# A change to a kernel

A Trainium2 kernel in raw Bass. Each change is traced through the code before it is run; then its result is given, and at the end why.

## The inputs

From the reference program:

~~~python
kernel_name = 'mk_xattn_ffn_d2_seqx_r4_27e445'
~~~

The reference program's inputs, by name, type and shape:

~~~text
x: float32 [4, 512, 256]
ctx_1024: float32 [4, 1601, 256]
mask_Bx1xSxS2_ik1: int32 [4, 1, 512, 1601]
L0_xattn_Wq: float32 [256, 256]
L0_xattn_bq: float32 [256]
L0_xattn_Wk: float32 [256, 256]
L0_xattn_bk: float32 [256]
L0_xattn_Wv: float32 [256, 256]
L0_xattn_bv: float32 [256]
L0_ffn_w_q: float32 [256, 512]
L0_ffn_w_k: float32 [256, 512]
L0_ffn_w_gate: float32 [256, 64]
L0_ffn_value_experts: float32 [8, 8, 256, 64]
L0_ffn_output_experts: float32 [8, 8, 64, 256]
L1_xattn_wq_w: float32 [256, 256]
L1_xattn_wq_b: float32 [256]
L1_xattn_wk_w: float32 [256, 256]
L1_xattn_wk_b: float32 [256]
L1_xattn_wv_w: float32 [256, 256]
L1_xattn_wv_b: float32 [256]
L1_xattn_fo_w: float32 [256, 256]
L1_xattn_fo_b: float32 [256]
L1_ffn_gate_weight: float32 [32, 256]
L1_ffn_gate_up_proj: float32 [32, 384, 256]
L1_ffn_down_proj: float32 [32, 256, 192]
~~~

## The kernel

This version passes the check below. Parts that the changes do not touch are left out, as marked.

~~~python
from contextlib import ExitStack, contextmanager
import numpy as np
import concourse.bass as bass
from concourse import mybir
ALU = mybir.AluOpType
ACT = mybir.ActivationFunctionType
AX_X = mybir.AxisListType.X
F32 = mybir.dt.float32
BF16 = mybir.dt.bfloat16
I32 = mybir.dt.int32
P = 128
NB, S, D = 4, 512, 256
SK = 1601
NT = S // P
NC = D // P
NKT = -(-SK // P)
KW = [min(P, SK - P * i) for i in range(NKT)]
BANK = 512
NKC = -(-SK // BANK)
KC = [min(BANK, SK - BANK * i) for i in range(NKC)]
# ... lines 21 to 25 left out
HC, DC = 16, 16
SCALE_C = float(D) ** -0.5
NG, GH = 4, 4
NS = 3
VW = 32
TERMS = [(0, 0), (0, 1), (0, 2), (1, 0), (1, 1), (2, 0)]
KROWS = len(TERMS) * DC
MASKED = -1e20
ED, KD = 32, 8
# ... lines 35 to 38 left out
class Build:
# ... lines 40 to 42 left out
    def sb(self, ctx, name, shape, dt=F32):
        return ctx.enter_context(self.nc.sbuf_tensor(name, shape, dt))
    def sem(self, name):
        s = self.ctx.enter_context(self.nc.semaphore(name))
        self.sems.append(s)
        return s
    @contextmanager
    def semaphores(self):
        self.sems = []
        with ExitStack() as self.ctx:
            yield
            numbers = sorted(s.num for s in self.sems)
            self.nc.sync.sem_clear(range(numbers[0], numbers[-1] + 1))
            self.nc.all_engine_barrier()
# ... lines 57 to 66 left out
def norm_vector(v, k, n, x, xn):
# ... lines 68 to 78 left out
def norm_scalar(act, k, n):
    act.wait_ge(n.aggr, NT)
    k.nc.scalar.activation(k.std[:, :], k.mv[:, :, 1], ACT.Sqrt, bias=k.eps[:, 0:1]).then_inc(n.std, 1)
def norm_tensor(pe, k, n, xn):
    for t in range(NT):
        pe.wait_ge(n.normed, t + 1)
        for c in range(NC):
            mm = pe.transpose(k.ps[:, c, t * P:(t + 1) * P], xn[:, t, c * P:(c + 1) * P], k.ident[:, :])
    mm.then_inc(n.turned, 1)
def turned_scalar(act, k, n, xT):
    act.wait_ge(n.turned, 1)
    k.nc.scalar.copy(xT[:, 0, :], k.ps[:, 0, :]).then_inc(n.xT_a, 1)
def turned_vector(v, k, n, xT):
    v.wait_ge(n.turned, 1)
    v.tensor_copy(xT[:, 1, :], k.ps[:, 1, :]).then_inc(n.xT_v, 1)
def turned_wait(eng, n):
    eng.wait_ge(n.xT_a, 1)
    eng.wait_ge(n.xT_v, 1)
def setup(k, A):
# ... lines 98 to 100 left out
    with ExitStack() as own:
        zeros = k.sb(own, "zeros", [P, NSLOT * D // P // ZFILL])
        block = own.enter_context(nc.Block())
        @block.gpsimd
        def _(g):
# ... lines 106 to 125 left out
        def _(v):
            v.memset(k.eps[:, :], EPS).then_inc(eps_done, 1)
            for e in range(EB):
                v.memset(k.desc[:, e:e + 1], float(EB - e)).then_inc(eps_done, 1)
            v.memset(k.gp[:, :, :], 0.0).then_inc(eps_done, 1)
            for i in range(KD):
                v.memset(k.number[:, i:i + 1], float(i + 1)).then_inc(eps_done, 1)
            for e in range(ED):
                v.memset(k.base[:, e:e + 1], float(CAP * e - NSLOT)).then_inc(eps_done, 1)
            v.memset(k.carry[:, :], 0.0).then_inc(eps_done, 1)
            v.memset(zeros[:, :], 0.0).then_inc(zeros_done, 1)
        @block.sync
        def _(sp):
            sp.wait_ge(zeros_done, 1)
            for i in range(ZFILL):
                sp.dma_start(k.table_in.rearrange("(i p r) d -> i p (r d)", i=ZFILL, p=P)[i], zeros[:, :]).then_inc(k.zeroed, 16)
            sp.wait_ge(k.zeroed, 16 * ZFILL)
            n = 0
            for dst, src in k.weights(A):
                sp.dma_start(dst, src).then_inc(loaded, 16)
                n += 1
            sp.wait_ge(loaded, 16 * n)
def attention_a(k, A, b):
    k.ld_vx, k.ld_ox = k.sem("ld_vx"), k.sem("ld_ox")
    nc, ps = k.nc, k.ps
# ... lines 151 to 156 left out
    with ExitStack() as own:
# ... lines 158 to 163 left out
        prob = k.sb(own, "a_prob", [P, 2, SK])
        pT = k.sb(own, "a_pT", [P, NKT, P])
        oT = k.sb(own, "a_oT", [P, NC, P])
        xb = k.sb(own, "a_xb", [P, NT, D])
        ctxT = k.sb(own, "a_ctxT", [P, NC, SK])
        block = own.enter_context(nc.Block())
        @block.sync
        def _(sp):
# ... lines 172 to 184 left out
        def _(g):
            g.wait_ge(ld_x, 16)
            g.tensor_tensor(xb[:, :, :], k.x[:, :, :], k.bvA[:, :].unsqueeze(1).to_broadcast([P, NT, D]),
                            ALU.add).then_inc(xb_done, 1)
        @block.tensor
        def _(pe):
# ... lines 191 to 208 left out
            def scores(t):
                if t == 0:
                    pe.wait_ge(qk_ev, NC)
                    pe.wait_ge(ld_ctxT, 16)
                else:
                    pe.wait_ge(exped, t)
                for i in range(NKC):
                    for c in range(NC):
                        mm = pe.matmul(ps[:, i, 0:KC[i]], qk[:, c, t * P:(t + 1) * P],
                                       ctxT[:, c, i * BANK:i * BANK + KC[i]], start=c == 0, stop=c == NC - 1)
                mm.then_inc(s_mm, 1)
# ... lines 220 to 261 left out
        def _(act):
            norm_scalar(act, k, n)
            turned_scalar(act, k, n, k.xT)
            for m in range(NC):
                act.wait_ge(q_mm, m + 1)
                nc.scalar.activation(qT[:, m, :], ps[:, 2 + m, :], ACT.Identity,
                                     bias=k.bqA[:, m:m + 1]).then_inc(q_ev, 1)
            for i in range(NT + 1):
# ... lines 270 to 276 left out
                if i >= 1:
                    t = i - 1
                    for g in (1, 3):
                        act.wait_ge(turned, NKC * t + g + 1)
                        w = min(4, NKT - 4 * g)
                        rows = P if w == 4 else KW[-1]
# ... lines 283 to 287 left out
        def _(v):
# ... lines 289 to 323 left out
def attention_b(k, A, b):
    nc, ps = k.nc, k.ps
    n = NormSems(k, "nb")
    (qk_mm, q_ev, k_ev, g_mm, g_exp, g_one, g_sig, g_top, g_eq, g_key, g_first, g_pick, g_gm, val_mm, val_mul,
     val_sum, val_two, s_mm, top, exped, rinv, gp_done, turned, g_turned, ev_a, ev_v, pv_mm, o_ev, sel_mm, out_mm, x_done, zero_q, split) = (
# ... lines 329 to 332 left out
    SC = [(1, 384), (2, 0), (1, 0), (0, 0)]
# ... lines 334 to 337 left out
    with ExitStack() as own:
# ... lines 339 to 348 left out
        prob = k.sb(own, "b_prob", [P, 2, 10 * P])
        pT = k.sb(own, "b_pT", [P, 10 * P])
        oT = k.sb(own, "b_oT", [P, S])
# ... lines 352 to 355 left out
        block = own.enter_context(nc.Block())
        @block.gpsimd
        def _(g):
            g.memset(qz[:, :, :], 0.0).then_inc(zero_q, 1)
            for u in range(HB * NT):
                h, t = u // NT, u % NT
                g.wait_ge(val_sum, u + 1)
                g.tensor_copy(val[:, t, h, 1, :], val[:, t, h, 0, :]).then_inc(val_two, 1)
        @block.tensor
        def _(pe):
# ... lines 366 to 389 left out
            def scores(h):
# ... lines 391 to 394 left out
                for o, t in enumerate(ORDER):
                    if h >= 1:
                        pe.wait_ge(exped, NT * (h - 1) + DONE[o])
                    bank, off = SC[t]
# ... lines 399 to 427 left out
            def values(h):
# ... lines 429 to 460 left out
        def _(act):
# ... lines 462 to 471 left out
            def probabilities(h):
                for o, t in enumerate(ORDER):
# ... lines 474 to 476 left out
                    bank, off = SC[t]
# ... lines 478 to 486 left out
            for h in range(HB):
# ... lines 488 to 493 left out
                nc.scalar.copy(oT[:, :], ps[:, 5, :]).then_inc(o_ev, 1)
        @block.vector
        def _(v):
            norm_vector(v, k, n, k.x, k.xn)
            turned_vector(v, k, n, k.xT)
            for m in range(HB // 2):
                v.wait_ge(qk_mm, 2 * m + 2)
                v.tensor_copy(kT[:, m, :], ps[:, 4 + m % 2, :]).then_inc(k_ev, 1)
            v.wait_ge(g_exp, 1)
            v.tensor_scalar(gate[:, 1, :], gate[:, 0, :], 1.0, None, ALU.add).then_inc(g_one, 1)
# ... lines 504 to 510 left out
            v.tensor_tensor(g8[0], g8[2], gtop[:, 0, :].unsqueeze(2).to_broadcast(wide), ALU.is_equal).then_inc(g_eq, 1)
            v.wait_ge(g_eq, 1)
            v.tensor_tensor(g8[1], g8[0], k.desc[:, :].unsqueeze(1).to_broadcast(wide), ALU.mult).then_inc(g_key, 1)
# ... lines 514 to 516 left out
            v.tensor_tensor(g8[0], g8[1], gtop[:, 1, :].unsqueeze(2).to_broadcast(wide), ALU.is_equal).then_inc(g_pick, 1)
            v.wait_ge(g_pick, 1)
            gma = gm[:, :, :, :].rearrange("p t h e -> p (t h) e")
            v.tensor_tensor(gma, g8[0], g8[2], ALU.mult).then_inc(g_gm, 1)
            v.wait_ge(g_gm, 1)
            for u in range(HB * NT):
# ... lines 523 to 526 left out
                v.tensor_tensor(tmp[:, u % 2, :].rearrange("p (e d) -> p e d", e=EB),
                                ps[:, u % 2, :].rearrange("p (e d) -> p e d", e=EB),
                                gm[:, t, h, :].unsqueeze(2).to_broadcast([P, EB, DB]), ALU.mult).then_inc(val_mul, 1)
                v.wait_ge(val_mul, u + 1)
                v.tensor_reduce(val[:, t, h, 0, :], tmp[:, u % 2, :].rearrange("p (e d) -> p d e", e=EB), AX_X,
                                ALU.add).then_inc(val_sum, 1)
            def maxima(h):
                for o, t in enumerate(ORDER):
                    v.wait_ge(s_mm, NT * h + DONE[o])
                    bank, off = SC[t]
                    v.tensor_reduce(mx[:, h, t:t + 1], ps[:, bank, off:off + (t + 1) * P], AX_X, ALU.max,
                                    negate=True).then_inc(top, 1)
            def split_gates(h):
# ... lines 540 to 543 left out
                v.tensor_tensor(gr[:, 0, :, :], gm[:, :, h, :], ri[:, h, :].unsqueeze(2).to_broadcast([P, NT, EB]),
                                ALU.mult).then_inc(gs, 1)
# ... lines 546 to 557 left out
            for h in range(HB):
# ... lines 559 to 564 left out
                v.tensor_copy(gT[:, :], ps[:, 4, 0:BANK // 2].bitcast(BF16)).then_inc(ev_v, 1)
# ... lines 566 to 568 left out
                for j in range(NJ):
                    v.wait_ge(sel_mm, NJ * h + j + 1)
                    v.tensor_tensor(og[:, h % 2, j, :], oT[:, :], ps[:, 3 + j % 2, :], ALU.mult).then_inc(ev_v, 1)
            v.wait_ge(out_mm, HB)
            for t in range(NT):
                v.tensor_tensor(k.x[:, t, :], k.x[:, t, :], ps[:, 6 + t // 2, (t % 2) * D:(t % 2 + 1) * D],
                                ALU.add).then_inc(x_done, 1)
def split3(v, sem, at, f, parts, rest):
    v.tensor_copy(parts[0], f).then_inc(sem, 1)
    v.wait_ge(sem, at + 1)
    v.tensor_tensor(rest, f, parts[0], ALU.subtract).then_inc(sem, 1)
    v.wait_ge(sem, at + 2)
    v.tensor_copy(parts[1], rest).then_inc(sem, 1)
# ... lines 582 to 698 stand in the diff
     o_nat, o_turned, oT_a, oT_v, f_mm, f_ev, xb_done, saved, ones) = (
        k.sem("d_" + x) for x in (
            "ld_m", "mx_mm", "mx_v", "neg", "split_m", "m_turned", "m_row", "s_mm", "exp", "pv_mm",
            "acc_ev", "acc_turned", "o_rec", "o_nat", "o_turned", "oT_a", "oT_v", "f_mm", "f_ev", "xb", "saved", "ones"))
    NU = NT * GH * NKC
    with ExitStack() as own:
        kS = k.sb(own, "kS", [P, NS, GH, SK + SK % 2], BF16)
        qS = k.sb(own, "qS", [P, NS, GH, S], BF16)
        mp = k.sb(own, "d_mp", [P, NT, GH, NKC])
        m1 = k.sb(own, "d_m1", [P, 2, NT * GH])
        m3 = k.sb(own, "d_m3", [P, NT, 3, GH], BF16)
        mrow = k.sb(own, "d_mrow", [3 * GH, S], BF16)
        prob = k.sb(own, "d_prob", [P, 2, GH, S])
        acc = k.sb(own, "d_acc", [P, S])
        rec = k.sb(own, "d_rec", [P, NT, GH])
# ... lines 714 to 740 stand in the diff
        @block.gpsimd
        def _(g):
            for i in range(NS):
                g.memset(kS[KROWS:KROWS + 3, i, :, :].rearrange("p h s -> p (h s)").bitcast(F32), TWO_ONES).then_inc(ones, 1)
# ... lines 745 to 750 stand in the diff
                t, h, i = u // (GH * NKC), u // NKC % GH, u % NKC
                n = NU * g + u
                if u == 0:
                    pe.wait_ge(ld_q[g % NS], 16 * len(TERMS) * (g // NS + 1))
                    pe.wait_ge(ld_k[g % NS], 16 * len(TERMS) * (g // NS + 1))
                if n >= 2:
                    pe.wait_ge(mx_v, n - 1)
                pe.matmul(ps[:, 5 + n % 2, 0:KC[i]], qS[0:KROWS, g % NS, h, t * P:(t + 1) * P],
                          kS[0:KROWS, g % NS, h, i * BANK:i * BANK + KC[i]], start=True, stop=True).then_inc(mx_mm, 1)
            def turn_maxima(g):
                pe.wait_ge(split_m, 4 * (g + 1))
                if g >= 2:
                    pe.wait_ge(o_nat, g - 1)
                for t in range(NT):
# ... lines 765 to 772 stand in the diff
                if g + i >= 1:
# ... lines 774 to 791 stand in the diff
                pe.wait_ge(m_row, min(g + 2, NG))
                if g >= 1:
                    pe.wait_ge(o_nat, g)
# ... lines 795 to 820 stand in the diff
                    pe.wait_ge(exped, 2 * NKT * NG)
                    pe.wait_ge(o_nat, NG)
                for c in range(NC):
                    mm = pe.transpose(ps[:, c, t * P:(t + 1) * P], oN[:, t, c * P:(c + 1) * P], k.ident[:, :])
            mm.then_inc(o_turned, 1)
            pe.wait_ge(oT_a, 1)
            pe.wait_ge(oT_v, 1)
            for t in range(NT):
                if t >= 2:
                    pe.wait_ge(f_ev, t - 1)
                for c in range(NC):
                    mm = pe.matmul(ps[:, 2 + t % 2, 0:D], oT[:, c, t * P:(t + 1) * P], k.woC[:, c, :],
                                   start=c == 0, stop=c == NC - 1)
# ... lines 834 to 839 stand in the diff
                    for a in range(2):
                        act.wait_ge(s_mm, 2 * (NKT * g + i) + a + 1)
                        if NKT * g + i >= 2:
                            act.wait_ge(pv_mm, NKT * g + i - 1)
                        nc.scalar.activation(prob[0:w, i % 2, 2 * a:2 * a + 2, :], ps[0:w, 2 * a:2 * a + 2, :],
                                             ACT.Exp, scale=SCALE_C).then_inc(exped, 1)
                act.wait_ge(pv_mm, NKT * (g + 1))
                if g >= 1:
                    act.wait_ge(acc_turned, g)
                nc.scalar.copy(acc[:, :], ps[:, 4, :]).then_inc(acc_ev, 1)
            act.wait_ge(o_turned, 1)
            nc.scalar.copy(oT[:, 0, :], ps[:, 0, :]).then_inc(oT_a, 1)
        @block.vector
# ... lines 853 to 863 stand in the diff
                    v.wait_ge(split_m, 4 * g)
                v.tensor_reduce(m1[:, 0, :], mp[:, :, :, :].rearrange("p t h i -> p (t h) i"), AX_X, ALU.max,
                                negate=True).then_inc(neg, 1)
                v.wait_ge(neg, g + 1)
                if g >= 1:
                    v.wait_ge(m_turned, g)
                f = [m1[:, i, :].rearrange("p (t h) -> p t h", t=NT) for i in range(2)]
                split3(v, split_m, 4 * g, f[0], [m3[:, :, i, :] for i in range(3)], f[1])
# ... lines 872 to 874 left out
                v.tensor_copy(mrow[:, :], ps[0:3 * GH, 7, 0:BANK // 2].bitcast(BF16)).then_inc(m_row, 1)
            def outputs(g):
                v.wait_ge(acc_turned, g + 1)
                o = ps[:, 7, :].rearrange("p (t h c) -> p t h c", t=NT, h=GH)
                v.reciprocal(rec[:, :, :], o[:, :, :, DC]).then_inc(o_rec, 1)
                v.wait_ge(o_rec, g + 1)
# ... lines 881 to 892 stand in the diff
            v.wait_ge(xb_done, 1)
            for t in range(NT):
                v.wait_ge(f_mm, t + 1)
                v.tensor_tensor(k.x[:, t, :], ps[:, 2 + t % 2, 0:D], xb[:, t, :], ALU.add).then_inc(f_ev, 1)
def route(k, A, b):
    nc, ps = k.nc, k.ps
    n = NormSems(k, "nd")
    (l_mm, l_top, l_sub, exped, top8, out8, picked, den, rden, weight, step, counted, slotted, saved) = (
        k.sem("r_" + x) for x in (
            "l_mm", "l_top", "l_sub", "exp", "top8", "out8", "picked", "den", "rden", "weight", "step", "counted",
            "slotted", "saved"))
    with ExitStack() as own:
# ... lines 905 to 908 left out
        rest = k.sb(own, "r_rest", [P, NT, ED])
# ... lines 910 to 922 left out
        block = own.enter_context(nc.Block())
        @block.tensor
        def _(pe):
            norm_tensor(pe, k, n, k.xn)
            turned_wait(pe, n)
# ... lines 928 to 941 left out
        def _(act):
            norm_scalar(act, k, n)
            turned_scalar(act, k, n, k.xT)
            act.wait_ge(l_sub, 1)
            nc.scalar.activation(e[:, :, :], logit[:, :, :], ACT.Exp).then_inc(exped, 1)
        @block.vector
        def _(v):
# ... lines 949 to 959 left out
            for t in range(NT):
                v.wait_ge(top8, t + 1)
                v.match_replace(rest[:, t, :], best[:, t, :], e[:, t, :], -1.0).then_inc(out8, 1)
            v.wait_ge(out8, NT)
            v.tensor_scalar(sel[:, :, :], rest[:, :, :], 0.0, None, ALU.is_lt).then_inc(picked, 1)
            v.tensor_scalar(selb[:, :, :], rest[:, :, :], 0.0, None, ALU.is_lt).then_inc(picked, 1)
            v.tensor_reduce(dn[:, 0, :], best[:, :, :], AX_X, ALU.add).then_inc(den, 1)
# ... lines 967 to 969 left out
            v.tensor_tensor(w[:, :, :], e[:, :, :], dn[:, 1, :].unsqueeze(2).to_broadcast(wide), ALU.mult).then_inc(weight, 1)
            v.wait_ge(picked, 1)
            a, z, s, m = sel, c0, 1, 0
            while s < ED:
                v.tensor_tensor(z[:, :, s:], a[:, :, s:], a[:, :, 0:ED - s], ALU.add).then_inc(step, 1)
# ... lines 975 to 978 left out
            v.tensor_tensor(z[:, :, :], a[:, :, :], sel[:, :, :], ALU.mult).then_inc(step, 1)
            v.wait_ge(step, m + 1)
            four = [P, NT, KD, ED]
            v.tensor_tensor(hot[:, :, :, :], z[:, :, :].unsqueeze(2).to_broadcast(four),
                            k.number[:, :].unsqueeze(1).unsqueeze(3).to_broadcast(four), ALU.is_equal).then_inc(step, 1)
            v.wait_ge(counted, 1)
            pps = ps[:, 3, 0:NT * ED].rearrange("p (t e) -> p t e", e=ED)
            v.tensor_tensor(pos[:, :, :], pps, k.carry[:, :].unsqueeze(1).to_broadcast(wide), ALU.add).then_inc(step, 1)
            v.wait_ge(step, m + 3)
            v.tensor_tensor(k.carry[:, :], k.carry[:, :], ps[:, 3, NT * ED:(NT + 1) * ED], ALU.add).then_inc(step, 1)
# ... lines 989 to 1008 left out
        def _(g):
            g.wait_ge(slotted, 1)
            g.wait_ge(k.zeroed, 16 * ZFILL)
            for t in range(NT):
                for i in range(KD):
                    j = t * KD + i
                    g.indirect_dma_start(out=k.table_in[:, :], out_offset=bass.IndirectOffsetOnAxis(
                        ap=slot[:, j:j + 1], axis=0), in_=k.xn[:, t, :], in_offset=None,
                        bounds_check=NSLOT - 1, oob_is_err=False).then_inc(k.scattered, 16)
            g.wait_ge(k.scattered, (b + 1) * (16 * NT * KD))
        @block.sync
        def _(sp):
            sp.wait_ge(slotted, 2)
            sp.dma_start(k.slots[bass.ds(b, 1)].rearrange("a p j -> p (a j)"), slot[:, :]).then_inc(saved, 16)
            sp.dma_start(k.choice_w[bass.ds(b, 1)].rearrange("a p j -> p (a j)"), wk[:, :]).then_inc(saved, 16)
            sp.wait_ge(saved, 32)
def experts(k, A):
    nc, ps = k.nc, k.ps
# ... lines 1027 to 1029 left out
    stored = [k.sem(f"e_stored{i}") for i in range(2)]
    FH = FD // 2
    with ExitStack() as own:
# ... lines 1033 to 1040 left out
        block = own.enter_context(nc.Block())
        @block.sync
        def _(sp):
            for e in range(ED):
                if e >= 3:
                    sp.wait_ge(d_mm, e - 2)
                i = e % 3
                sp.dma_start(buf[:, i], k.table_in[e * CAP:(e + 1) * CAP].rearrange("(s p) d -> p s d", p=P)).then_inc(ld[i], 16)
                sp.dma_start(up[:, i], A["D_up"][e].rearrange("(c p) f -> p c f", p=P)).then_inc(ld[i], 16)
                sp.dma_start(down[:, i], A["D_down"][e].rearrange("(j f) d -> f j d", f=FH)).then_inc(ld[i], 16)
        @block.tensor
        def _(pe):
# ... lines 1053 to 1088 left out
        def _(act):
# ... lines 1090 to 1113 left out
        def _(v):
            v.memset(zrow[:, :], 0.0).then_inc(zero_row, 1)
            def read_out(e):
                v.wait_ge(d_mm, e + 1)
                if e >= 2:
                    v.wait_ge(stored[e % 2], 16 * (e // 2))
                v.tensor_copy(o[:, e % 2].rearrange("p s d -> p (s d)"), ps[:, 6 + e % 2, :]).then_inc(o_ev, 1)
            for e in range(ED):
# ... lines 1122 to 1125 left out
                v.tensor_tensor(hT[:, e % 2].rearrange("p c s -> p (c s)"), sg[:, e % 2].rearrange("p c s -> p (c s)"),
                                ps[0:FH, 4 + e % 2, :], ALU.mult).then_inc(h_done, 1)
# ... lines 1128 to 1130 left out
def combine(k, out):
    nc = k.nc
    NTT = NB * NT
    ld_x = [k.sem(f"g_x{i}") for i in range(2)]
    stored = [k.sem(f"g_out{i}") for i in range(2)]
    ld_w, acc = k.sem("g_ld_w"), k.sem("g_acc")
    with ExitStack() as own:
        slot = k.sb(own, "g_slot", [P, NB, NT * KD], I32)
        wk = k.sb(own, "g_wk", [P, NB, NT * KD])
        rows = k.sb(own, "g_rows", [P, 2, KD, D])
        x = k.sb(own, "g_x", [P, 2, D])
        block = own.enter_context(nc.Block())
# ... lines 1143 to 1145 left out
        def _(sp):
            sp.dma_start(slot[:, :, :], k.slots.rearrange("b p j -> p b j")).then_inc(ld_w, 16)
            sp.dma_start(wk[:, :, :], k.choice_w.rearrange("b p j -> p b j")).then_inc(ld_w, 16)
            for t in range(NTT + 1):
                if t < NTT:
                    if t >= 2:
                        sp.wait_ge(stored[t % 2], 16 * (t // 2))
                    sp.dma_start(x[:, t % 2, :], xt[t]).then_inc(ld_x[t % 2], 16)
                if t >= 1:
                    sp.wait_ge(acc, KD * t)
                    sp.dma_start(ot[t - 1], x[:, (t - 1) % 2, :]).then_inc(stored[(t - 1) % 2], 16)
            for i in range(2):
                sp.wait_ge(stored[i], 16 * (NTT // 2))
        @block.gpsimd
        def _(g):
            g.wait_ge(ld_w, 32)
            for t in range(NTT):
                if t >= 2:
                    g.wait_ge(acc, KD * (t - 1))
                for i in range(KD):
                    j = (t % NT) * KD + i
                    g.indirect_dma_start(out=rows[:, t % 2, i, :], out_offset=None, in_=k.table_out[:, :],
                                         in_offset=bass.IndirectOffsetOnAxis(ap=slot[:, t // NT, j:j + 1], axis=0),
                                         bounds_check=NSLOT, oob_is_err=False).then_inc(k.gathered[t % 2], 16)
        @block.vector
        def _(v):
            v.wait_ge(ld_w, 32)
            for t in range(NTT):
                v.wait_ge(ld_x[t % 2], 16 * (t // 2 + 1))
                v.wait_ge(k.gathered[t % 2], 16 * KD * (t // 2 + 1))
                for i in range(KD):
                    j = (t % NT) * KD + i
                    if i:
                        v.wait_ge(acc, KD * t + i)
                    v.scalar_tensor_tensor(out=x[:, t % 2, :], in0=rows[:, t % 2, i, :], scalar=wk[:, t // NT, j:j + 1],
                                           in1=x[:, t % 2, :], op0=ALU.mult, op1=ALU.add).then_inc(acc, 1)
class Row(Build):
    def __init__(self, nc, ctx):
        super().__init__(nc, ctx)
        def sb(name, shape, dt=F32):
            return self.sb(ctx, name, shape, dt)
        def dram(name, shape, dt):
            return nc.dram_tensor(name, shape, dt, kind="Internal").ap()
        self.ps = ctx.enter_context(nc.psum_tensor("ps", [P, 8, BANK], F32))
        self.ident = sb("ident", [P, P])
        self.identb = sb("identb", [P, P], BF16)
# ... lines 1192 to 1199 left out
        self.x = sb("x", [P, NT, D])
        self.xn = sb("xn", [P, NT, D])
        self.xT = sb("xT", [P, NC, S])
        self.gp = sb("gp", [P, NT, P], BF16)
        self.wqA, self.wkTA, self.wvA = (sb(x, [P, NC, D]) for x in ("wqA", "wkTA", "wvA"))
        self.bqA, self.bkA, self.bqC, self.bkC = (sb(x, [P, NC]) for x in ("bqA", "bkA", "bqC", "bkC"))
        self.bvA, self.bvC, self.boC = (sb(x, [P, D]) for x in ("bvA", "bvC", "boC"))
        self.wqB, self.wkB = (sb(x, [P, NC, HB * DB]) for x in ("wqB", "wkB"))
# ... lines 1208 to 1214 stand in the diff
        self.slots = dram("slots", [NB, P, NT * KD], I32)
        self.choice_w = dram("choice_w", [NB, P, NT * KD], F32)
        self.onesb = sb("onesb", [P, P], BF16)
        self.before = sb("before", [P, P], BF16)
        self.number = sb("number", [P, KD])
        self.base = sb("base", [P, ED])
        self.carry = sb("carry", [P, ED])
        self.wgD = sb("wgD", [P, NC, ED])
        self.zeroed = ctx.enter_context(nc.semaphore("zeroed"))
        self.scattered = ctx.enter_context(nc.semaphore("scattered"))
        self.gathered = [ctx.enter_context(nc.semaphore(f"gathered{i}")) for i in range(2)]
    def weights(self, A):
        for dst, src in ((self.wqA, "A_wq"), (self.wkTA, "A_wkT"), (self.wvA, "A_wv"), (self.wqB, "B_wq"),
                         (self.wkB, "B_wk"), (self.wgB, "B_wg"), (self.wqC, "C_wq"), (self.wkC, "C_wk"),
                         (self.wvC, "C_wv"), (self.woC, "C_wo"), (self.wgD, "D_wg")):
            yield dst[:, :, :], A[src].rearrange("(c p) n -> p c n", p=P)
        for dst, src in ((self.bqA, "A_bq"), (self.bkA, "A_bk"), (self.bqC, "C_bq"), (self.bkC, "C_bk")):
            yield dst[:, :], A[src]
        for dst, src in ((self.bvA, "A_bv"), (self.bvC, "C_bv"), (self.boC, "C_bo")):
            yield dst[:, :], A[src].partition_broadcast(P)
def program(nc, A, out):
    with ExitStack() as whole:
# ... lines 1237 to 1242 stand in the diff
                k.oxB = k.sb(second, "oxB", [P, HB, NJ, D])
# ... lines 1244 to 1255 stand in the diff
            combine(k, out)
def layouts(i):
    import numpy as _np
    c = _np.ascontiguousarray
    vx, ox = _np.asarray(i["L0_ffn_value_experts"]), _np.asarray(i["L0_ffn_output_experts"])
    ctx, mask = _np.asarray(i["ctx_1024"]), _np.asarray(i["mask_Bx1xSxS2_ik1"])[:, 0]
    T = lambda x: _np.asarray(x).T
    cols = lambda x: _np.asarray(x).reshape(-1, 128).T
    a = {
        "x": i["x"], "ctx": ctx, "ctxT": ctx.transpose(0, 2, 1), "mask": mask, "maskT": mask.transpose(0, 2, 1),
# ... lines 1266 to 1278 left out
def kernel(**inputs):
# ... lines 1280 to 1282 left out
    arrays, A = {}, {}
    for name, a in layouts(inputs).items():
        arrays[f"in_{name}"] = a
        A[name] = nc.dram_tensor(f"in_{name}", a.shape, mybir.dt.from_np(a.dtype), kind="ExternalInput").ap()
# ... lines 1287 to 1290 left out
~~~

## The check

Each version is built for the chip and then run in the instruction-level simulator with its race detector on. The run must end, and the outputs must be finite and agree with the reference within bounds. A version can fail by a data race, a semaphore race, a deadlock, NaN or inf, wrong values, a read of memory that it has not written, or a refusal by the build. The simulator fills memory that was never written with NaN and refuses most reads of bytes that still belong to an earlier tile.

## Change 1, to the kernel above

~~~diff
--- before.py
+++ after.py
@@ -582,117 +582,83 @@
     v.wait_ge(sem, at + 3)
     v.tensor_tensor(parts[2], rest, parts[1], ALU.subtract).then_inc(sem, 1)
     return at + 4
-def project_c(k, A, b, vaug):
+def context_c(k, A, b):
+    nc, ps = k.nc, k.ps
+    ld_ctxT = [k.sem(f"x_ld_ctxT{i}") for i in range(2)]
+    (k_mm, k_ev, v_mm, v_ev, split_k, stored) = (
+        k.sem("x_" + x) for x in ("k_mm", "k_ev", "v_mm", "v_ev", "split_k", "stored"))
+    with ExitStack() as own:
+        kf = k.sb(own, "x_kf", [P, NC, SK])
+        k3 = k.sb(own, "x_k3", [P, 2, 3, NC, SK], BF16)
+        rest = k.sb(own, "x_rest", [P, 2, SK])
+        vf = k.sb(own, "x_vf", [P, 2, NKT, D])
+        ctxT = k.sb(own, "x_ctxT", [P, 2, NC, SK])
+        block = own.enter_context(nc.Block())
+        @block.sync
+        def _(sp):
+            for r in range(2):
+                sp.dma_start(ctxT[:, r], A["ctxT"][bass.ds(2 * b + r, 1)].rearrange("a (c p) s -> p (a c) s", p=P)).then_inc(ld_ctxT[r], 16)
+            for r in range(2):
+                for m in range(NC):
+                    sp.wait_ge(split_k, 4 * (NC * r + m + 1))
+                    sp.dma_start(k.k_parts[bass.ds(2 * b + r, 1), :, m * P:(m + 1) * P, :].rearrange("a i p s -> p (a i) s"),
+                                 k3[:, r, :, m, :]).then_inc(stored, 16)
+                sp.wait_ge(v_ev, NKT * (r + 1))
+                sp.dma_start(k.v_all[bass.ds(2 * b + r, 1), :, 0:NKT - 1].rearrange("a p t d -> p (a t) d"),
+                             vf[:, r, 0:NKT - 1]).then_inc(stored, 16)
+                sp.dma_start(k.v_all[bass.ds(2 * b + r, 1), 0:KW[-1], NKT - 1].rearrange("a p d -> p (a d)"),
+                             vf[0:KW[-1], r, NKT - 1]).then_inc(stored, 16)
+            sp.wait_ge(stored, 16 * 2 * (NC + 2))
+        @block.tensor
+        def _(pe):
+            for r in range(2):
+                pe.wait_ge(ld_ctxT[r], 16)
+                for m in range(NC):
+                    for i in range(NKC):
+                        if r + m:
+                            pe.wait_ge(k_ev, NKC * (NC * r + m - 1) + i + 1)
+                        for c in range(NC):
+                            mm = pe.matmul(ps[:, i, 0:KC[i]], k.wkC[:, c, m * P:(m + 1) * P],
+                                           ctxT[:, r, c, i * BANK:i * BANK + KC[i]], start=c == 0, stop=c == NC - 1)
+                        mm.then_inc(k_mm, 1)
+                for i in range(NKT):
+                    n = NKT * r + i
+                    if n >= 4:
+                        pe.wait_ge(v_ev, n - 3)
+                    for c in range(NC):
+                        mm = pe.matmul(ps[0:KW[i], 4 + n % 4, 0:D], ctxT[:, r, c, i * P:i * P + KW[i]], k.wvC[:, c, :],
+                                       start=c == 0, stop=c == NC - 1)
+                    mm.then_inc(v_mm, 1)
+        @block.scalar
+        def _(act):
+            for r in range(2):
+                for m in range(NC):
+                    if r:
+                        act.wait_ge(split_k, 4 * (m + 1) - 2)
+                    for i in range(NKC):
+                        act.wait_ge(k_mm, NKC * (NC * r + m) + i + 1)
+                        nc.scalar.activation(kf[:, m, i * BANK:i * BANK + KC[i]], ps[:, i, 0:KC[i]], ACT.Identity,
+                                             bias=k.bkC[:, m:m + 1]).then_inc(k_ev, 1)
+        @block.vector
+        def _(v):
+            at = 0
+            for r in range(2):
+                for m in range(NC):
+                    v.wait_ge(k_ev, NKC * (NC * r + m + 1))
+                    if at >= 8:
+                        v.wait_ge(split_k, at - 4)
+                    at = split3(v, split_k, at, kf[:, m, :], [k3[:, r, i, m, :] for i in range(3)], rest[:, m % 2, :])
+                for i in range(NKT):
+                    n = NKT * r + i
+                    v.wait_ge(v_mm, n + 1)
+                    v.tensor_tensor(vf[0:KW[i], r, i, :], ps[0:KW[i], 4 + n % 4, 0:D], k.bvC[0:KW[i], :], ALU.add).then_inc(v_ev, 1)
+def attention_c(k, A, b):
     nc, ps = k.nc, k.ps
     n = NormSems(k, "nc")
     ld_maskN = [k.sem(f"c_ld_maskN{i}") for i in range(2)]
     ld_maskT = [k.sem(f"c_ld_maskT{i}") for i in range(2)]
-    (ld_ctxT, k_mm, k_ev, v_mm, v_ev, q_mm, q_ev, split_k, split_q, stored, biasN, biasT, tail) = (
-        k.sem("c_" + x) for x in ("ld_ctxT", "k_mm", "k_ev", "v_mm", "v_ev", "q_mm", "q_ev",
-                                  "split_k", "split_q", "stored", "biasN", "biasT", "tail"))
-    with ExitStack() as own:
-        kf = k.sb(own, "c_kf", [P, NC, SK])
-        k3 = k.sb(own, "c_k3", [P, 3, NC, SK], BF16)
-        qf = k.sb(own, "c_qf", [P, NC, S])
-        q3 = k.sb(own, "c_q3", [P, 3, NC, S], BF16)
-        rest = k.sb(own, "c_rest", [P, NC, SK])
-        ctxT = k.sb(own, "c_ctxT", [P, NC, SK])
-        rawN = k.sb(own, "c_rawN", [P, 2, SK], I32)
-        rawT = k.sb(own, "c_rawT", [P, 2, 2, S], I32)
-        block = own.enter_context(nc.Block())
-        pairs = [(i, min(2, NKT - i)) for i in range(0, NKT, 2)]
-        @block.gpsimd
-        def _(g):
-            g.memset(vaug[:, :, :, DC:DC + 1], 1.0).then_inc(tail, 1)
-            g.memset(vaug[:, :, :, DC + 1:VW], 0.0).then_inc(tail, 1)
-            for j, (i, w) in enumerate(pairs):
-                g.wait_ge(ld_maskT[j % 2], 16 * (j // 2 + 1))
-                g.tensor_scalar(k.maskT[0:KW[i], i:i + w, :], rawT[0:KW[i], j % 2, 0:w, :], 0.0, MASKED, ALU.is_equal,
-                                ALU.mult).then_inc(biasT, 1)
-        @block.tensor
-        def _(pe):
-            pe.wait_ge(ld_ctxT, 16)
-            for m in range(NC):
-                for i in range(NKC):
-                    if m:
-                        pe.wait_ge(k_ev, i + 1)
-                    for c in range(NC):
-                        mm = pe.matmul(ps[:, 2 + i, 0:KC[i]], k.wkC[:, c, m * P:(m + 1) * P],
-                                       ctxT[:, c, i * BANK:i * BANK + KC[i]], start=c == 0, stop=c == NC - 1)
-                    mm.then_inc(k_mm, 1)
-            norm_tensor(pe, k, n, k.xn)
-            for i in range(NKT):
-                if i >= 2:
-                    pe.wait_ge(v_ev, i - 1)
-                for c in range(NC):
-                    mm = pe.matmul(ps[0:KW[i], 6 + i % 2, 0:D], ctxT[:, c, i * P:i * P + KW[i]], k.wvC[:, c, :],
-                                   start=c == 0, stop=c == NC - 1)
-                mm.then_inc(v_mm, 1)
-            turned_wait(pe, n)
-            pe.wait_ge(k_ev, NC * NKC)
-            for m in range(NC):
-                for c in range(NC):
-                    mm = pe.matmul(ps[:, 2 + m, :], k.wqC[:, c, m * P:(m + 1) * P], k.xT[:, c, :],
-                                   start=c == 0, stop=c == NC - 1)
-                mm.then_inc(q_mm, 1)
-        @block.scalar
-        def _(act):
-            norm_scalar(act, k, n)
-            for m in range(NC):
-                for i in range(NKC):
-                    act.wait_ge(k_mm, NKC * m + i + 1)
-                    nc.scalar.activation(kf[:, m, i * BANK:i * BANK + KC[i]], ps[:, 2 + i, 0:KC[i]], ACT.Identity,
-                                         bias=k.bkC[:, m:m + 1]).then_inc(k_ev, 1)
-            turned_scalar(act, k, n, k.xT)
-            for m in range(NC):
-                act.wait_ge(q_mm, m + 1)
-                nc.scalar.activation(qf[:, m, :], ps[:, 2 + m, :], ACT.Identity,
-                                     bias=k.bqC[:, m:m + 1]).then_inc(q_ev, 1)
-        @block.vector
-        def _(v):
-            norm_vector(v, k, n, k.x, k.xn)
-            turned_vector(v, k, n, k.xT)
-            for i in range(NKT):
-                v.wait_ge(v_mm, i + 1)
-                v.tensor_tensor(vaug[0:KW[i], i, :, 0:DC], ps[0:KW[i], 6 + i % 2, 0:D].rearrange("p (h d) -> p h d", d=DC),
-                                k.bvC[0:KW[i], :].rearrange("p (h d) -> p h d", d=DC), ALU.add).then_inc(v_ev, 1)
-            at = 0
-            v.wait_ge(q_ev, NC)
-            split3(v, split_q, 0, qf[:, :, :], [q3[:, i, :, :] for i in range(3)], rest[:, :, 0:S])
-            v.wait_ge(split_q, 4)
-            for m in range(NC):
-                v.wait_ge(k_ev, NKC * (m + 1))
-                at = split3(v, split_k, at, kf[:, m, :], [k3[:, i, m, :] for i in range(3)], rest[:, m, :])
-            for t in range(NT):
-                v.wait_ge(ld_maskN[t % 2], 16 * (t // 2 + 1))
-                v.tensor_scalar(k.maskN[:, t, :], rawN[:, t % 2, :], 0.0, MASKED, ALU.is_equal,
-                                ALU.mult).then_inc(biasN, 1)
-        @block.sync
-        def _(sp):
-            sp.dma_start(ctxT[:, :, :], A["ctxT"][bass.ds(b, 1)].rearrange("a (c p) s -> p (a c) s", p=P)).then_inc(ld_ctxT, 16)
-            for t in range(2):
-                sp.dma_start(rawN[:, t % 2, :], A["mask"][bass.ds(b, 1), t * P:(t + 1) * P].rearrange(
-                    "a p s -> p (a s)")).then_inc(ld_maskN[t % 2], 16)
-            for j, (i, w) in enumerate(pairs):
-                if j >= 2:
-                    sp.wait_ge(biasT, j - 1)
-                rows = KW[i + w - 1]
-                sp.dma_start(rawT[0:rows, j % 2, 0:w, :], A["maskT"][bass.ds(b, 1), i * P:i * P + (w - 1) * P + rows].rearrange(
-                    "a (w p) s -> p (a w) s", w=w)).then_inc(ld_maskT[j % 2], 16)
-            sp.wait_ge(split_q, 4)
-            for i in range(3):
-                sp.dma_start(k.q_parts[i].rearrange("(c p) s -> p c s", p=P), q3[:, i, :, :]).then_inc(stored, 16)
-            for m in range(NC):
-                sp.wait_ge(split_k, 4 * (m + 1))
-                for i in range(3):
-                    sp.dma_start(k.k_parts[i, m * P:(m + 1) * P, :], k3[:, i, m, :]).then_inc(stored, 16)
-            for t in range(2, NT):
-                sp.wait_ge(biasN, t - 1)
-                sp.dma_start(rawN[:, t % 2, :], A["mask"][bass.ds(b, 1), t * P:(t + 1) * P].rearrange(
-                    "a p s -> p (a s)")).then_inc(ld_maskN[t % 2], 16)
-            sp.wait_ge(stored, 16 * 3 * (1 + NC))
-def attention_c(k, A, b, vaug):
-    nc, ps = k.nc, k.ps
+    (ld_v, v_ev, q_mm, q_ev, split_q, stored, biasN, biasT, tail) = (
+        k.sem("c_" + x) for x in ("ld_v", "v_ev", "q_mm", "q_ev", "split_q", "stored", "biasN", "biasT", "tail"))
     ld_k = [k.sem(f"d_ld_k{i}") for i in range(NS)]
     ld_q = [k.sem(f"d_ld_q{i}") for i in range(NS)]
     (ld_m, mx_mm, mx_v, neg, split_m, m_turned, m_row, s_mm, exped, pv_mm, acc_ev, acc_turned, o_rec,
@@ -714,27 +680,56 @@
         oN = k.sb(own, "d_oN", [P, NT, D])
         oT = k.sb(own, "d_oT", [P, NC, S])
         xb = k.sb(own, "d_xb", [P, NT, D])
+        maskN = k.sb(own, "maskN", [P, NT, SK], BF16)
+        maskT = k.sb(own, "maskT", [P, NKT, S], BF16)
+        vaug = k.sb(own, "vaug", [P, NKT, HC, VW])
+        q3 = k.sb(own, "c_q3", [P, 3, NC, S], BF16)
+        rawN = k.sb(own, "c_rawN", [P, 2, SK], I32)
+        rawT = k.sb(own, "c_rawT", [P, 2, 2, S], I32)
+        qf, rest = oT, oN[:, :, :].rearrange("p t d -> p (t d)").rearrange("p (c s) -> p c s", c=NC)
+        vf = prob[:, :, :, :].rearrange("p a h s -> p (a h s)")[:, 0:NKT * D].rearrange("p (t d) -> p t d", d=D)
         block = own.enter_context(nc.Block())
+        pairs = [(i, min(2, NKT - i)) for i in range(0, NKT, 2)]
+        def load_q(eng, g):
+            for r, (i, j) in enumerate(TERMS):
+                eng.dma_start(qS[r * DC:(r + 1) * DC, g % NS, :, :], k.q_parts[j, g * GH * DC:(g + 1) * GH * DC].rearrange(
+                    "(h d) s -> d h s", d=DC)).then_inc(ld_q[g % NS], 16)
         @block.sync
         def _(sp):
-            def load(g):
-                if g >= NS:
-                    sp.wait_ge(s_mm, 2 * NKT * (g - NS + 1))
+            def load_k(g):
                 for r, (i, j) in enumerate(TERMS):
-                    sp.dma_start(qS[r * DC:(r + 1) * DC, g % NS, :, :], k.q_parts[j, g * GH * DC:(g + 1) * GH * DC].rearrange(
-                        "(h d) s -> d h s", d=DC)).then_inc(ld_q[g % NS], 16)
-                for r, (i, j) in enumerate(TERMS):
-                    sp.dma_start(kS[r * DC:(r + 1) * DC, g % NS, :, 0:SK], k.k_parts[i, g * GH * DC:(g + 1) * GH * DC].rearrange(
-                        "(h d) s -> d h s", d=DC)).then_inc(ld_k[g % NS], 16)
-            for g in range(NS):
-                load(g)
+                    sp.dma_start(kS[r * DC:(r + 1) * DC, g % NS, :, 0:SK], k.k_parts[bass.ds(b, 1), i, g * GH * DC:(g + 1) * GH * DC].rearrange(
+                        "a (h d) s -> d (a h) s", d=DC)).then_inc(ld_k[g % NS], 16)
+            def load_maskN(t):
+                sp.dma_start(rawN[:, t % 2, :], A["mask"][bass.ds(b, 1), t * P:(t + 1) * P].rearrange(
+                    "a p s -> p (a s)")).then_inc(ld_maskN[t % 2], 16)
+            load_maskN(0)
+            load_k(0)
+            load_maskN(1)
+            sp.dma_start(vf[:, 0:NKT - 1, :], k.v_all[bass.ds(b, 1), :, 0:NKT - 1, :].rearrange("a p t d -> p (a t) d")).then_inc(ld_v, 16)
+            sp.dma_start(vf[0:KW[-1], NKT - 1, :], k.v_all[bass.ds(b, 1), 0:KW[-1], NKT - 1, :].rearrange("a p d -> p (a d)")).then_inc(ld_v, 16)
+            for t in range(2, NT):
+                sp.wait_ge(biasN, t - 1)
+                load_maskN(t)
+            for j, (i, w) in enumerate(pairs):
+                if j >= 2:
+                    sp.wait_ge(biasT, j - 1)
+                rows = KW[i + w - 1]
+                sp.dma_start(rawT[0:rows, j % 2, 0:w, :], A["maskT"][bass.ds(b, 1), i * P:i * P + (w - 1) * P + rows].rearrange(
+                    "a (w p) s -> p (a w) s", w=w)).then_inc(ld_maskT[j % 2], 16)
+            sp.wait_ge(stored, 16)
+            for g in range(1, NS):
+                load_k(g)
+                load_q(sp, g)
             for g in range(NG):
                 sp.wait_ge(m_row, g + 1)
                 for i in range(3):
                     sp.dma_start(qS[KROWS + i:KROWS + i + 1, g % NS, :, :],
                                  mrow[i * GH:(i + 1) * GH, :]).then_inc(ld_m, 16)
                 if g >= 1 and g + NS - 1 < NG:
-                    load(g + NS - 1)
+                    sp.wait_ge(s_mm, 2 * NKT * g)
+                    load_k(g + NS - 1)
+                    load_q(sp, g + NS - 1)
             sp.wait_ge(f_ev, NT)
             sp.dma_start(k.x_mid[bass.ds(b, 1)].rearrange("a (t p) d -> p (a t) d", p=P), k.x[:, :, :]).then_inc(saved, 16)
             sp.wait_ge(saved, 16)
@@ -745,6 +740,12 @@
             g.wait_ge(ones, NS)
             g.tensor_tensor(xb[:, :, :], k.x[:, :, :], k.boC[:, :].unsqueeze(1).to_broadcast([P, NT, D]),
                             ALU.add).then_inc(xb_done, 1)
+            g.memset(vaug[:, :, :, DC:DC + 1], 1.0).then_inc(tail, 1)
+            g.memset(vaug[:, :, :, DC + 1:VW], 0.0).then_inc(tail, 1)
+            for j, (i, w) in enumerate(pairs):
+                g.wait_ge(ld_maskT[j % 2], 16 * (j // 2 + 1))
+                g.tensor_scalar(maskT[0:KW[i], i:i + w, :], rawT[0:KW[i], j % 2, 0:w, :], 0.0, MASKED, ALU.is_equal,
+                                ALU.mult).then_inc(biasT, 1)
         @block.tensor
         def _(pe):
             def maxima(g, u):
@@ -765,8 +766,10 @@
                     mm = pe.transpose(ps[0:3 * GH, 7, 0:BANK // 2].bitcast(BF16)[:, t * P:(t + 1) * P],
                                       m3[:, t, :, :].rearrange("p a h -> p (a h)"), k.identb[:, :])
                 mm.then_inc(m_turned, 1)
-            def scores(g, i, a):
+            def scores(g, i, a, between):
                 w = KW[i]
+                if g == 0 and a == 0 and i % 2 == 0:
+                    pe.wait_ge(biasT, i // 2 + 1)
                 if i == 0 and a == 0:
                     pe.wait_ge(ld_m, 48 * (g + 1))
                     pe.wait_ge(ones, min(g + 1, NS))
@@ -774,18 +777,25 @@
                     pe.wait_ge(exped, 2 * (NKT * g + i) - 1 + a)
                 for j in range(2):
                     h = 2 * a + j
-                    pe.matmul(ps[0:w, h, :], k.identb[0:w, 0:w], k.maskT[0:w, i, :], start=True, stop=False)
+                    pe.matmul(ps[0:w, h, :], k.identb[0:w, 0:w], maskT[0:w, i, :], start=True, stop=False)
                     mm = pe.matmul(ps[0:w, h, :], kS[0:KROWS + 3, g % NS, h, i * P:i * P + w],
                                    qS[0:KROWS + 3, g % NS, h, :], start=False, stop=True)
-                mm.then_inc(s_mm, 1)
-            def values(g, i):
+                    if j:
+                        mm.then_inc(s_mm, 1)
+                    between()
+            def values(g, i, between):
                 w = KW[i]
                 pe.wait_ge(exped, 2 * (NKT * g + i) + 2)
+                if g == 0 and i == 0:
+                    pe.wait_ge(tail, 2)
+                    pe.wait_ge(v_ev, 2)
                 if g >= 1 and i == 0:
                     pe.wait_ge(acc_ev, g)
                 for h in range(GH):
                     mm = pe.matmul(ps[VW * h:VW * (h + 1), 4, :], vaug[0:w, i, GH * g + h, :],
                                    prob[0:w, i % 2, h, :], start=i == 0, stop=i == NKT - 1)
+                    if h == 1:
+                        between()
                 mm.then_inc(pv_mm, 1)
             def turn_out(g):
                 pe.wait_ge(acc_ev, g + 1)
@@ -795,26 +805,35 @@
                 for t in range(NT):
                     mm = pe.transpose(ps[:, 7, t * P:(t + 1) * P], acc[:, t * P:(t + 1) * P], k.ident[:, :])
                 mm.then_inc(acc_turned, 1)
+            norm_tensor(pe, k, n, k.xn)
+            turned_wait(pe, n)
+            for m in range(NC):
+                for c in range(NC):
+                    mm = pe.matmul(ps[:, 2 + m, :], k.wqC[:, c, m * P:(m + 1) * P], k.xT[:, c, :],
+                                   start=c == 0, stop=c == NC - 1)
+                mm.then_inc(q_mm, 1)
             for u in range(NU):
                 maxima(0, u)
             turn_maxima(0)
             for g in range(NG):
-                u = 0
+                chunks = iter(range(NU if g + 1 < NG else 0))
+                def maximum():
+                    u = next(chunks, None)
+                    if u is not None:
+                        maxima(g + 1, u)
                 for i in range(NKT):
-                    scores(g, i, 0)
-                    scores(g, i, 1)
-                    if i == 0 and g >= 1:
+                    scores(g, i, 0, maximum)
+                    scores(g, i, 1, maximum)
+                    if i == 1 and g >= 1:
                         turn_out(g - 1)
                     if i >= 1:
-                        values(g, i - 1)
-                    if g + 1 < NG:
-                        for _ in range(6):
-                            if u < NU:
-                                maxima(g + 1, u)
-                                u += 1
-                        if i == NKT - 1:
-                            turn_maxima(g + 1)
-                values(g, NKT - 1)
+                        values(g, i - 1, maximum)
+                if g + 1 < NG:
+                    for u in chunks:
+                        maxima(g + 1, u)
+                values(g, NKT - 1, lambda: None)
+                if g + 1 < NG:
+                    turn_maxima(g + 1)
             turn_out(NG - 1)
             for t in range(NT):
                 if t == 0:
@@ -834,6 +853,21 @@
                 mm.then_inc(f_mm, 1)
         @block.scalar
         def _(act):
+            norm_scalar(act, k, n)
+            turned_scalar(act, k, n, k.xT)
+            for m in range(NC):
+                act.wait_ge(q_mm, m + 1)
+                nc.scalar.activation(qf[:, m, :], ps[:, 2 + m, :], ACT.Identity,
+                                     bias=k.bqC[:, m:m + 1]).then_inc(q_ev, 1)
+            act.wait_ge(split_q, 4)
+            act.dma_start(k.q_parts.rearrange("i (c p) s -> p i c s", p=P), q3[:, :, :, :]).then_inc(stored, 16)
+            act.wait_ge(stored, 16)
+            load_q(act, 0)
+            act.wait_ge(ld_v, 32)
+            act.wait_ge(tail, 2)
+            nc.scalar.copy(vaug[:, 0:NKT - 1, :, 0:DC], vf[:, 0:NKT - 1, :].rearrange("p t (h d) -> p t h d", d=DC)).then_inc(v_ev, 1)
+            nc.scalar.copy(vaug[0:KW[-1], NKT - 1, :, 0:DC], vf[0:KW[-1], NKT - 1, :].rearrange("p (h d) -> p h d", d=DC)).then_inc(v_ev, 1)
+            act.wait_ge(v_ev, 2)
             for g in range(NG):
                 for i in range(NKT):
                     w = KW[i]
@@ -853,11 +887,13 @@
         def _(v):
             def maxima(g):
                 for u in range(NU):
+                    if u == 8 and g >= 2:
+                        outputs(g - 2)
                     t, h, i = u // (GH * NKC), u // NKC % GH, u % NKC
                     n = NU * g + u
                     v.wait_ge(mx_mm, n + 1)
                     bank = ps[:, 5 + n % 2, 0:KC[i]]
-                    v.tensor_tensor_reduce(bank, bank, k.maskN[:, t, i * BANK:i * BANK + KC[i]], 1.0, -3.0e38,
+                    v.tensor_tensor_reduce(bank, bank, maskN[:, t, i * BANK:i * BANK + KC[i]], 1.0, -3.0e38,
                                            ALU.add, ALU.max, mp[:, t, h, i:i + 1]).then_inc(mx_v, 1)
                 v.wait_ge(mx_v, NU * (g + 1))
                 if g >= 1:
@@ -881,12 +917,25 @@
                 v.tensor_tensor(oN[:, :, GH * DC * g:GH * DC * (g + 1)].rearrange("p t (h c) -> p t h c", h=GH),
                                 o[:, :, :, 0:DC], rec[:, :, :].unsqueeze(3).to_broadcast([P, NT, GH, DC]),
                                 ALU.mult).then_inc(o_nat, 1)
+            norm_vector(v, k, n, k.x, k.xn)
+            turned_vector(v, k, n, k.xT)
+            def bias(t):
+                v.wait_ge(ld_maskN[t % 2], 16 * (t // 2 + 1))
+                v.tensor_scalar(maskN[:, t, :], rawN[:, t % 2, :], 0.0, MASKED, ALU.is_equal,
+                                ALU.mult).then_inc(biasN, 1)
+            bias(0)
+            bias(1)
+            v.wait_ge(q_ev, NC)
+            split3(v, split_q, 0, qf[:, :, :], [q3[:, i, :, :] for i in range(3)], rest)
+            for t in range(2, NT):
+                bias(t)
+            v.wait_ge(biasN, NT)
+            v.wait_ge(split_q, 4)
             maxima(0)
             for g in range(NG):
-                if g >= 1:
-                    outputs(g - 1)
                 if g + 1 < NG:
                     maxima(g + 1)
+            outputs(NG - 2)
             outputs(NG - 1)
             v.wait_ge(o_turned, 1)
             v.tensor_copy(oT[:, 1, :], ps[:, 1, :]).then_inc(oT_v, 1)
@@ -1208,7 +1257,8 @@
         self.wgB = sb("wgB", [P, NC, HB * EB])
         self.wqC, self.wkC, self.wvC, self.woC = (sb(x, [P, NC, D]) for x in ("wqC", "wkC", "wvC", "woC"))
         self.q_parts = dram("q_parts", [3, D, S], BF16)
-        self.k_parts = dram("k_parts", [3, D, SK], BF16)
+        self.k_parts = dram("k_parts", [NB, 3, D, SK], BF16)
+        self.v_all = dram("v_all", [NB, P, NKT, D], F32)
         self.x_mid = dram("x_mid", [NB, S, D], F32)
         self.table_in = dram("table_in", [NSLOT, D], F32)
         self.table_out = dram("table_out", [NSLOT + 1, D], F32)
@@ -1237,6 +1287,9 @@
         k = Row(nc, whole)
         with k.semaphores():
             setup(k, A)
+        with nc.Fori(0, NB // 2) as b:
+            with k.semaphores():
+                context_c(k, A, b)
         with nc.Fori(0, NB) as b:
             with k.semaphores(), ExitStack() as second:
                 k.vxB = k.sb(second, "vxB", [P, NC, HB, EB * DB])
@@ -1244,12 +1297,7 @@
                 attention_a(k, A, b)
                 attention_b(k, A, b)
             with k.semaphores():
-                with ExitStack() as third:
-                    k.maskN = k.sb(third, "maskN", [P, NT, SK], BF16)
-                    k.maskT = k.sb(third, "maskT", [P, NKT, S], BF16)
-                    vaug = k.sb(third, "vaug", [P, NKT, HC, VW])
-                    project_c(k, A, b, vaug)
-                    attention_c(k, A, b, vaug)
+                attention_c(k, A, b)
                 route(k, A, b)
         with k.semaphores():
             experts(k, A)
~~~

### Trace

1. Hunks, in order.
- `project_c` becomes `context_c` (own `Fori` over NB/2, two rows each): `x_kf`, `x_k3`, `x_rest`, `x_vf`, `x_ctxT`, banks 0-7, new semaphores.
- `attention_c` takes the query projection, the masks, `vaug`, and the aliases `qf`=`oT`, `rest`=`oN`, `vf`=`prob`.
- Sync: reordered loads. GpSimd: `vaug` tails and `maskT`.
- Tensor: maxima spread by `between`; `turn_out` at `i == 1`; `turn_maxima` after the last `values`.
- Scalar: q evacuation, `q_parts` store, `load_q(act, 0)`, `vaug` copies.
- Vector: norm, biases, split, and `outputs(g - 2)` at `u == 8`.
- DRAM: `k_parts` gains NB, `v_all` is new; `program` gains a loop.

2. `context_c`, tensor and scalar. Banks 0-3 hold k. r=0, m=1 waits `k_ev` i+1. r=1, m=0 waits 4*(2-1)+i+1 = 5..8, the evacuations of r=0, m=1. Values use bank 4+n%4: n=4 waits `v_ev` 1, n=25 waits 22, each the earlier reader of that bank. Can scalar overwrite `kf` too soon in r=1? It waits `split_k` 2 for m=0 and 6 for m=1. In `split3` only the first two instructions read `f`, so 2 and 6 are exactly those last readers.

3. `context_c`, vector and sync. `rest` slot m%2 returns at at=8 with a wait for 4 and at=12 with a wait for 8; the last reader is the fourth instruction of that earlier split, so both counts cover it. `k3` and `vf` are indexed by r and never reused within a trip. Vector does two splits, then 13 value adds; tensor stalls at n=4 until vector gets there, and the splits need only `k_ev` 8, already issued. Stores number 4 per r, 8*16 = 128 = `16 * 2 * (NC + 2)`. The last value tile writes and stores 65 partitions, and `attention_c` reads `0:KW[-1]` there, so the unwritten part of `v_all` is never read. Full-count waits are what the Trainium skill asks before dependent use of a DMA.

4. New views: could a size-one batch dimension refuse to merge in `"a p t d -> p (a t) d"`? The passing mask load `"a p s -> p (a s)"` merges a size-one `a` of nonmatching stride, so the builder accepts that form. `q_parts` as `p i c s` has i stride twice c's 2-chunk stride, so it collapses to six rows.

5. Aliases. `vf` takes 13*256 = 3328 of `prob`'s 4096 floats. DMA fills it; scalar waits `ld_v` 32, copies, then `act.wait_ge(v_ev, 2)` before any Exp writes `prob`. `qf` is written by scalar, read by vector after `q_ev` 2; scalar later waits `split_q` 4, before it writes `oT`. `rest` in `oN` is finished by vector's `split_q` 4 wait before any `outputs`. `vaug` columns: GpSimd writes 16..31, scalar 0..15 after `tail` 2; tensor waits `tail` 2 and `v_ev` 2. The tail memset covers every partition, and 65 rows are used in the last tile.

6. Removed block barrier between projection and attention. Does `q_parts` reach its readers? Scalar waits `split_q` 4, stores, waits `stored` 16, then `load_q(act, 0)`; sync waits `stored` 16 before loading 1 and 2. Banks 0 and 1 from `norm_tensor` are released by `turned_wait`. Banks 2 and 3 are read by scalar for `qf`, and the first score write has no `exped` wait. The chain `q_ev`, `split_q`, `stored`, `ld_q[0]`, waited by tensor at u=0 of the maxima, orders it.

7. Masks. `rawN` slot 0 is refilled after `biasN` 1, slot 1 after 2; vector's t=2 wait is 32 and its DMA is issued only after t=0 was consumed, so no mixed count. `rawT`: seven pairs, the last i=12, 65 rows; j=2 waits `biasT` 1. Tensor waits `biasT` i//2+1, ending at 7. `maskN` is covered by `v.wait_ge(biasN, NT)`.

8. Sync progress: it waits `biasN` 2 (vector after norm), `biasT` 5, `stored`, then loops over `m_row`. None of these need sync beyond loads already issued: group 0 maxima need `load_k(0)` and scalar's `load_q`. The reload for group 3 waits `s_mm` 26, all of group 0's scores, so slot 0 is free; `ld_q[0]` then reaches 192, as tensor expects.

9. Count of `between`: i=0 gives 4, each later i gives 4+1 = 5, so 4+60 = 64 = NU. The drain loop is empty. `mm` of `values` and `scores` is local, so `pv_mm` and `s_mm` stay on the right matmuls; s_mm is still two per tile. Maxima use banks 5/6, values bank 4, so no open group is disturbed.

10. Deadlock question at u=8. In g=1, u 0-3 go in i=0, u 4-7 in the scores of i=1, then `turn_out(0)`. It waits `acc_ev` 1 and `m_row` 2; both precede: scalar's copy follows `values(0,12)`, and `turn_maxima(1)` closed g=0. Tensor's u=7 needs vector only through u=5. Vector after u=7 calls `outputs(0)`, waits `acc_turned` 1, and gets it. g=2 repeats this with `outputs(1)`; `turn_out(1)` needs `m_row` 3 and `o_nat` 1. `outputs(2)` and `outputs(3)` follow at the end.

11. Bank 7. `turn_maxima(1)` follows scores that waited `ld_m` 48, hence `m_row` 1. `turn_out(0)` waits `m_row` 2; `turn_maxima(2)` waits `o_nat` 1; `turn_out(1)` `m_row` 3; `turn_maxima(3)` `o_nat` 2; `turn_out(2)` `m_row` 4; `turn_out(3)` `o_nat` 3. Every pair alternates with its reader. Bank 4: `values(g,0)` waits `acc_ev` g, after `turn_out` moved to i=1 too; `acc` is rewritten only after `acc_turned` g.

12. Prob rotation over the group edge: Exp number N waits `pv_mm` N-1; `values(g,12)` still precedes `scores(g+1,0)`, so it drains.

13. Space. `attention_c` now holds about 162,912 bytes per partition (previously 141,620 was the larger of its two phases). The printed `Row` tensors add roughly 41 KB, with some widths left out. That is below the about 208 KiB usable the Trainium skill states, though the total cannot be formed exactly. `context_c` needs 116,280.

14. Weighing: no fault emerged. The riskiest new access is the group-0 score write to banks 2 and 3, closed by `pe.wait_ge(ld_q[g % NS], ...)`; next is the `prob` alias, closed by `act.wait_ge(v_ev, 2)`. What remains is unseen lines and SBUF space. The forecast is that the version passes.

Verdict before the run: it passes the check (chance of passing: 83 in 100).

### Result

The version passed the check.

## Why change 1 passed

A near version read memory that it had not written, or went out of bounds:

~~~text
RuntimeError: Attempt to read data for sbuf tensor x_vf (id: 47) accessed memory that's partially uninitialized
~~~

From that version to this one:

~~~diff
--- before.py
+++ after.py
@@ -605,6 +605,9 @@
                                  k3[:, r, :, m, :]).then_inc(stored, 16)
                 sp.wait_ge(v_ev, NKT * (r + 1))
-                sp.dma_start(k.v_all[bass.ds(2 * b + r, 1)].rearrange("a p t d -> p (a t) d"), vf[:, r]).then_inc(stored, 16)
-            sp.wait_ge(stored, 16 * 2 * (NC + 1))
+                sp.dma_start(k.v_all[bass.ds(2 * b + r, 1), :, 0:NKT - 1].rearrange("a p t d -> p (a t) d"),
+                             vf[:, r, 0:NKT - 1]).then_inc(stored, 16)
+                sp.dma_start(k.v_all[bass.ds(2 * b + r, 1), 0:KW[-1], NKT - 1].rearrange("a p d -> p (a d)"),
+                             vf[0:KW[-1], r, NKT - 1]).then_inc(stored, 16)
+            sp.wait_ge(stored, 16 * 2 * (NC + 2))
         @block.tensor
         def _(pe):
@@ -822,5 +825,5 @@
                     scores(g, i, 0, maximum)
                     scores(g, i, 1, maximum)
-                    if i == 0 and g >= 1:
+                    if i == 1 and g >= 1:
                         turn_out(g - 1)
                     if i >= 1:
@@ -885,4 +888,6 @@
             def maxima(g):
                 for u in range(NU):
+                    if u == 8 and g >= 2:
+                        outputs(g - 2)
                     t, h, i = u // (GH * NKC), u // NKC % GH, u % NKC
                     n = NU * g + u
@@ -929,8 +934,7 @@
             maxima(0)
             for g in range(NG):
-                if g >= 1:
-                    outputs(g - 1)
                 if g + 1 < NG:
                     maxima(g + 1)
+            outputs(NG - 2)
             outputs(NG - 1)
             v.wait_ge(o_turned, 1)
~~~

The easiest place to break is the ragged last value tile in `context_c`. SK is 1601, so NKT is 13 and `KW[-1]` is 1601 - 12*128 = 65. Vector writes `vf[0:KW[i], r, i, :]`, so partitions 65 to 127 of tile 12 are never written.

The passing code stores `vf[:, r, 0:NKT - 1]` and then `vf[0:KW[-1], r, NKT - 1]`, which are exactly the written bytes. The closing wait counts both: 2 rows times (2 k stores + 2 value stores) times 16 is 128, the value of `16 * 2 * (NC + 2)`.

The near version stored `vf[:, r]` whole. Its message names `x_vf` as "partially uninitialized", which fits only that DMA's 63 unwritten partitions of tile 12. The deciding rule, that a DMA source must be wholly written, comes from the stated check and the message.

The near diff's moves of `turn_out` and `outputs` do not touch `x_vf`. On a chip the extra bytes would only reach `v_all` rows that the sliced reader in `attention_c` skips: not run.

The new bank-7 order also holds: `outputs(g - 2)` at `u == 8` comes after the eight maxima that tensor issues before `turn_out`. By the code, these moves also remove a second fault, a deadlock that the near version had not yet reached: in g=1 its tensor waits at u=2 for vector's first maximum of group 2, while vector waits in `outputs(0)` for the `turn_out(0)` that tensor issues only after u=3. The store's repair without these moves is not shown run.

The trace in hindsight. The forecast was right. Step 3 decided it: it found the 65 written partitions, the store and read of only those, and the count 128. Step 10 closed the other real risk, since tensor's u=7 needs `mx_v` only through u=5, so vector's halt before u=8 cannot starve it. Recounted and holding: 64 `between` calls, 162,912 and 116,280 bytes, `s_mm` 26, `ld_q[0]` 192. Step 4 rested on a guess about how the builder merges a size-one dimension, and step 13 on left-out widths; the result settles that the build accepts both.

To carry over. When a change stores a tiled buffer to DRAM whose last tile is ragged, check that the DMA's source covers only the partitions that the producer wrote, and that the final semaphore total counts any DMA added by the split.
